# A change to a kernel

A Trainium2 kernel in raw Bass. Each change is traced through the code before it is run; then its result is given, and at the end why.

## The inputs

From the reference program:

~~~python
kernel_name = 'mk_perceiver_d1_seqx_r4_9ce5fa'
~~~

The reference program's inputs, by name, type and shape:

~~~text
x: float32 [2, 256, 256]
ctx_1024: float32 [2, 4096, 256]
L0_xattn_Wq: float32 [256, 1024]
L0_xattn_bq: float32 [1024]
L0_xattn_Wk: float32 [256, 1024]
L0_xattn_bk: float32 [1024]
L0_xattn_Wv: float32 [256, 1024]
L0_xattn_bv: float32 [1024]
L0_xattn_Wo: float32 [1024, 256]
L0_xattn_bo: float32 [256]
L0_attn_W_q: float32 [256, 256]
L0_attn_W_k: float32 [256, 256]
L0_attn_W_v: float32 [256, 256]
L0_attn_W_o: float32 [256, 256]
L0_attn_W_down_kv: float32 [256, 64]
L0_attn_W_up_k: float32 [64, 256]
L0_attn_W_up_v: float32 [64, 256]
L0_ffn_w_gate: float32 [704, 256]
L0_ffn_w_up: float32 [704, 256]
L0_ffn_w_down: float32 [256, 704]
~~~

## The kernel

This version passes the check below. Parts that the changes do not touch are left out, as marked.

~~~python
from contextlib import ExitStack
import concourse.bass as bass
from concourse import mybir
ALU = mybir.AluOpType
ACT = mybir.ActivationFunctionType
AX = mybir.AxisListType
F32 = mybir.dt.float32
F32R = mybir.dt.float32r
P = 128
class Tail:
    def __init__(self, st, nc, ctxT_hi, ctxT_lo, D, DL, F, S):
        KT, QT, FT = D // P, S // P, (F + P - 1) // P
        room = 2 * ctxT_hi.shape[1] * ctxT_hi.shape[2]
        def take(name, shape):
# ... lines 15 to 19 left out
            return st.enter_context(nc.sbuf_tensor(name, [P] + shape, F32))
# ... lines 21 to 27 left out
        self.rel, self.relf, self.decay = (take(name, [QT, S]) for name in ("sa_rel", "sa_relf", "sa_decay"))
        self.hm = take("sa_hm", [8])
        take("ctx_rest", [room])
        sem = lambda name: st.enter_context(nc.semaphore(name))
        self.w_in = [sem(f"sa_w{i}") for i in range(7)]
        self.wg_in, self.wu_in, self.wd_in, self.zero_ok = sem("ff_wg"), sem("ff_wu"), sem("ff_wd"), sem("ff_zero")
        self.const, self.masks = sem("sa_const"), sem("sa_masks")
        self.decay_ok, self.kv_ok = sem("sa_decay_ok"), sem("sa_kv_ok")
        self.kvT_ps, self.kvT_ok, self.wc_ps, self.wc_ok = (sem(n) for n in ("sa_kvT_ps", "sa_kvT_ok", "sa_wc_ps",
                                                                              "sa_wc_ok"))
def cross_attention(nc, x, ctx, Wq, bq, Wk, bk, Wv, bv, Wo, bo, ident, y, ctxT_hi, ctxT_lo, tail, W_q, W_k, W_v, W_o,
                    W_down_kv, W_up_k, W_up_v, w_gate, w_up, w_down):
    B, S, D = x.shape
    CTX = ctx.shape[1]
    KT = D // P
    HD = 64
    H = Wq.shape[1] // HD
    QT = S // P
    CH = 1024
    NCH = CTX // CH
    PIECE = 512
    NP = CTX // PIECE
    GH = 4
# ... lines 51 to 58 left out
    KRING = 2
    VRING = 7
    ORING = 5
    PRING = 3
    SCALE = float(HD) ** -0.5
    EPS = 1e-5
    FIRST = 4
    assert TB == GH and STEPS == 16 and QT == 2
    with ExitStack() as st:
        def ps(name, shape):
            return st.enter_context(nc.psum_tensor(name, shape, F32))
        def tile(name, shape, dt=F32):
            return st.enter_context(nc.sbuf_tensor(name, shape, dt))
        def sem(name):
            return st.enter_context(nc.semaphore(name))
        psS = ps("psS", [P, QT, CH])
        psT = ps("psT", [P, 2, 512])
        psO = ps("psO", [P, 512])
        psW = ps("psW", [P, 512])
        kT = tile("kT", [P, KRING, 2, 2, PIECE], F32R)
# ... lines 79 to 84 left out
        oT = tile("oT", [P, GH, ORING, S])
# ... lines 86 to 96 left out
        negm = tile("negm", [P, 2, GH, QT, NCH])
        lsum = tile("lsum", [P, 2, GH, QT, NCH])
# ... lines 99 to 106 left out
        on = tile("on", [P, QT, GD])
# ... lines 108 to 121 left out
        s_x, s_bias = sem("s_x"), sem("s_bias")
        staged = [sem(f"staged{i}") for i in range(FIRST)]
        cst_in = sem("cst_in")
        raw_k, raw_v, raw_q, wo_in = sem("raw_k"), sem("raw_v"), sem("raw_q"), sem("wo_in")
        ident_ok, const_ok, bq8_ok = sem("ident_ok"), sem("const_ok"), sem("bq8_ok")
        ln_step, sd_ok, xn_ok, xnT_ps, xnT_h, xnT_l = (sem(f"ln{i}") for i in range(6))
        prep_ps, prep_h, prep_l = sem("prep_ps"), sem("prep_h"), sem("prep_l")
        k_ps, kraw_ok, khi_ok, k_split = sem("k_ps"), sem("kraw_ok"), sem("khi_ok"), sem("k_split")
        v_ps, v_hi, v_lo = sem("v_ps"), sem("v_hi"), sem("v_lo")
        wk_ok, wv_ok, wq_ok = sem("wk_ok"), sem("wv_ok"), sem("wq_ok")
        q_ps, qraw_ok, q_ok = sem("q_ps"), sem("qraw_ok"), sem("q_ok")
        s_ok, max_ok, exp_ok = sem("s_ok"), sem("max_ok"), sem("exp_ok")
        t_ok, ph_ok, pl_ok, av_ok, oc_ok = (sem(i) for i in ("t_ok", "ph_ok", "pl_ok", "av_ok", "oc_ok"))
        negM_ok, dif_ok, edif_ok, le_ok, L_ok, rL_ok, wts_ok = (
            sem(i) for i in ("negM_ok", "dif_ok", "edif_ok", "le_ok", "L_ok", "rL_ok", "wts_ok"))
        post_ps, comb = sem("post_ps"), sem("comb")
        o2_ps, o2_ok, y_ps, y_ok = sem("o2_ps"), sem("o2_ok"), sem("y_ps"), sem("y_ok")
        bo_in, bo_ok, part = sem("bo_in"), sem("bo_ok"), sem("part")
# ... lines 140 to 162 left out
        def _(sp):
            rows = lambda w, g: w.rearrange("(t p) n -> p t n", p=P)[:, :, cols(g)]
            def load_k(g):
                wait(sp, wq_ok, 2 * (g + 1) if g else 0)
                sp.dma_start(wraw[:, 1, :, :], rows(Wk, g)).then_inc(raw_k, 16)
            def load_q(g):
# ... lines 169 to 171 left out
                sp.dma_start(wraw[:, 1, :, :], rows(Wq, g)).then_inc(raw_q, 16)
            def load_v(g):
                wait(sp, wv_ok, 2 * g)
                sp.dma_start(wraw[:, 0, :, :], rows(Wv, g)).then_inc(raw_v, 16)
# ... lines 176 to 228 left out
            DL, F = W_down_kv.shape[1], w_gate.shape[0]
# ... lines 230 to 237 left out
            sp.dma_start(tail.wdn[:, :, :], w_down.rearrange("(t p) f -> p t f", p=P)).then_inc(tail.wd_in, 16)
        @block.gpsimd
        def _(pool):
# ... lines 241 to 245 left out
            def split_w(g, slot, w_s, raw, done):
                wait(pool, raw, 16 * (g + 1))
                src = wraw[:, slot, :, :]
                pool.tensor_copy(w_s[:, 0, :, :], src).then_inc(done, 1)
# ... lines 250 to 253 left out
            def split_q(g, p):
# ... lines 255 to 264 left out
                for half in range(2):
                    own, other = slice(HD * half, HD * half + HD), slice(HD - HD * half, 2 * HD - HD * half)
                    wait(pool, q_ok, n + 4)
                    pool.tensor_tensor(q_lo[other, 1, p, :], qraw[own, p, :], q_hi[own, 0, p, :].bitcast(F32),
                                       ALU.subtract).then_inc(q_ok, 1)
                wait(pool, q_ok, n + 6)
            def split_piece(m):
# ... lines 272 to 276 left out
                for h in range(2):
                    own = slice(HD * h, HD * h + HD)
                    pool.tensor_copy(kT[half, m // 2 % KRING, h, 0, :], raw[own, :]).then_inc(k_split, 1)
                    pool.tensor_tensor(kT[half, m // 2 % KRING, h, 1, :], raw[own, :], khi[own, :].bitcast(F32),
                                       ALU.subtract).then_inc(k_split, 1)
# ... lines 282 to 291 left out
            for n in range(N - LEAD):
# ... lines 293 to 304 left out
                if n == FIRST + KT * FIRST:
                    wait(pool, bo_in, 16)
                    wait(pool, xn_ok, B * QT)
                    pool.tensor_tensor(y[:, :, :], y[:, :, :], cst[:, 0, :].unsqueeze(1).to_broadcast([P, B * QT, D]),
                                       ALU.add).then_inc(bo_ok, 1)
                split_piece(n + LEAD)
            def add_out(g, k):
# ... lines 312 to 318 left out
                pool.tensor_tensor(oweighed[:, 0, :], oweighed[:, 0, :], oweighed[:, 1, :], ALU.add).then_inc(part, 1)
                wait(pool, part, 2 * k + 2)
                pool.tensor_tensor(on[:, qt, h * HD:(h + 1) * HD], oweighed[:, 0, 0:HD], oweighed[:, 0, HD:2 * HD],
                                   ALU.add).then_inc(comb, 1)
# ... lines 323 to 325 left out
            pool.memset(tail.win[:, :, tail.win.shape[2] - 1, :], 0.0).then_inc(tail.zero_ok, 1)
            pool.memset(tail.hm[:, :], 1.0).then_inc(tail.const, 1)
# ... lines 328 to 343 left out
        def _(pe):
            mm = pe.matmul
            def scores(n):
                g, c, h = place(n)
                if n % 2 == 0:
                    wait(pe, k_split, 4 * (n + 2))
                if c == 0:
                    wait(pe, q_ok, 6 * (2 * g + h // 2 + 1))
                for qt in range(QT):
                    wait(pe, exp_ok, 2 * (n - 1) + qt + 1)
                    for i, (q, part) in enumerate(((q_hi, 0), (q_lo, 0), (q_hi, 1))):
                        for half in range(2):
                            rows = slice(HD * half, HD * half + HD)
                            last = mm(psS[:, qt, half * PIECE:(half + 1) * PIECE], q[rows, (h + half) % 2, h // 2, qt * P:(qt + 1) * P],
                                      kT[rows, n // 2 % KRING, h % 2, part, :], start=(i == 0), stop=(i == 2))
                    last.then_inc(s_ok, 1)
            def turn(n, t):
                if t == 0:
                    wait(pe, exp_ok, 2 * n + 2)
# ... lines 363 to 369 left out
            def values(n, t):
# ... lines 371 to 377 left out
                for k in range(2):
                    w = v[:, unit % VRING, k, h, :, :].rearrange("p a d -> p (a d)")
                    at = (4 * n + t) % PRING
# ... lines 381 to 383 left out
                last.then_inc(av_ok, 1)
# ... lines 385 to 476 left out
            scores(0)
            pe.wait_ge(prep_l, 8)
            def bank_free(n):
                if n == 0:
                    pe.wait_ge(qraw_ok, 2)
                elif prep_unit(n - 1) is not None:
# ... lines 483 to 485 left out
            for n in range(N):
                g, k = n // STEPS, n % STEPS
                if n + 1 < N:
                    scores(n + 1)
# ... lines 490 to 492 left out
                elif k == 8 and g >= 1:
                    turn_o(g - 1)
                elif k == 9 and g >= 1:
                    project_o(g - 1)
                elif k in (13, 15) and g + 1 < GP:
                    project_q(g + 1, (k - 13) // 2, psW[:, 0:S])
                elif k >= 13 and g + 1 == GP:
# ... lines 500 to 503 left out
                if n + LEAD < N:
                    if k < 8 and g >= 1:
                        wait(pe, comb, 16 * (g - 1) + 2 * k + 1)
                    elif k == 8 and g >= 1:
                        wait(pe, o2_ok, 2 * g)
                    elif k == 9 and g >= 1:
                        wait(pe, y_ok, g)
                    elif k in (13, 15) and g + 1 < GP:
# ... lines 512 to 518 left out
                early = prep_unit(n) is not None
# ... lines 520 to 530 left out
                if u is not None:
# ... lines 532 to 536 left out
            pe.wait_ge(exp_ok, 2 * N)
# ... lines 538 to 547 left out
            for kt in range(KT):
                for half in range(KT):
                    last = mm(bank_T[1][:, kt * HD:(kt + 1) * HD], tail.wkvT[:, half, kt * P:(kt + 1) * P],
# ... lines 551 to 555 left out
        def _(act):
            def exp(n, qt):
                g, c, h = place(n)
                wait(act, max_ok, 2 * n + qt + 1)
                wait(act, t_ok, 4 * n if qt else 4 * (n - 1))
                act.activation(prob[:, prob_slot(n, qt), :], psS[:, qt, :], ACT.Exp,
                               bias=negm[:, g % 2, h, qt, c:c + 1],
                               accum_out=lsum[:, g % 2, h, qt, c:c + 1]).then_inc(exp_ok, 1)
            def k_raw(m, src):
# ... lines 565 to 567 left out
                dst = raw_of[m] if m < FIRST else kraw[:, :]
                pair = m // STEPS % QUADS * 2 + m % GH // 2
                act.activation(dst, src, ACT.Identity, bias=bkT[:, pair:pair + 1]).then_inc(kraw_ok, 1)
            def v_high(m, src):
                wait(act, v_ps, m + 1)
                if m >= VRING:
                    old = m - VRING
                    wait(act, av_ok, 4 * (old // GH * GH + GH - 1) + old % GH + 1)
                act.activation(v[:, m % VRING, :, :, 0, :], src.rearrange("p (k h d) -> p k h d", k=2, h=GH),
                               ACT.Copy).then_inc(v_hi, 1)
            def q_raw(g, p, src):
# ... lines 579 to 581 left out
                act.activation(qraw[:, p, :], src, ACT.Identity, bias=bqT[:, pair:pair + 1]).then_inc(qraw_ok, 1)
            def prep_high(u, src):
                half, keys = unit_at(u)
                wait(act, prep_ps, u + 1)
                act.activation(ctxT_hi[:, half, keys], src, ACT.Copy).then_inc(prep_h, 1)
            def p_high(n, t):
                i = 4 * n + t
                wait(act, t_ok, i + 1)
                wait(act, av_ok, i - PRING + 1)
                act.activation(pT_hi[:, i % PRING, :], psT[:, t % 2, :], ACT.Copy).then_inc(ph_ok, 1)
            def o_out(g):
                wait(act, o2_ps, g + 1)
                for half in range(2):
                    pair = g % QUADS * 2 + half
                    act.activation(o2T[:, half, :], psW[:, half * S:(half + 1) * S], ACT.Identity,
# ... lines 597 to 606 left out
            k_raw(0, psO[:, :])
# ... lines 608 to 614 left out
            for p in range(2):
                q_raw(0, p, (psO, psW)[p][:, 0:S])
# ... lines 617 to 622 left out
            for n in range(N):
# ... lines 624 to 627 left out
                elif k in (13, 15) and g + 1 < GP:
                    q_raw(g + 1, (k - 13) // 2, psW[:, 0:S])
# ... lines 630 to 647 left out
                wait(act, av_ok, 4 * n + 4)
                if c == 1:
                    wait(act, post_ps, 8 * (g - 1) + 2 * h + 2)
                act.activation(oT[:, h, out_slot(g, c), :], psO[:, 0:S], ACT.Copy).then_inc(oc_ok, 1)
                if prep_unit(n) is not None:
# ... lines 653 to 660 left out
            act.activation(tail.decay[:, :, :], tail.rel[:, :, :], ACT.Copy, scale=float(D) ** -0.5).then_inc(tail.decay_ok, 1)
# ... lines 662 to 664 left out
            act.activation(tail.wc[:, :, :].rearrange("p t n -> p (t n)"), bank_T[1][:, 0:KT * HD], ACT.Copy)\
# ... lines 666 to 668 left out
        def _(dve):
            def maximum(n, qt):
                g, c, h = place(n)
                wait(dve, s_ok, 2 * n + qt + 1)
                dve.tensor_reduce(negm[:, g % 2, h, qt, c:c + 1], psS[:, qt, :], AX.X, ALU.max, negate=True)\
                   .then_inc(max_ok, 1)
            def p_low(n, t):
                i = 4 * n + t
                wait(dve, ph_ok, i + 1)
                dve.tensor_tensor(pT_lo[:, i % PRING, :], psT[:, t % 2, :], pT_hi[:, i % PRING, :].bitcast(F32),
                                  ALU.subtract).then_inc(pl_ok, 1)
            def v_low(m, src):
                wait(dve, v_hi, m + 1)
                dve.tensor_tensor(v[:, m % VRING, :, :, 1, :], src.rearrange("p (k h d) -> p k h d", k=2, h=GH),
                                  v[:, m % VRING, :, :, 0, :].bitcast(F32), ALU.subtract).then_inc(v_lo, 1)
            def prep_low(u, src):
                half, keys = unit_at(u)
                wait(dve, prep_h, u + 1)
                dve.tensor_tensor(ctxT_lo[:, half, keys], src, ctxT_hi[:, half, keys].bitcast(F32), ALU.subtract)\
                   .then_inc(prep_l, 1)
            wide = lambda a: a[:, :].unsqueeze(2).to_broadcast([P, GH * QT, NCH])
            def weigh_max(g):
                own = lambda a: flat4(a[:, g % 2, :, :, :])
                wait(dve, max_ok, 2 * STEPS * (g + 1))
                dve.tensor_reduce(negM[:, :], own(negm), AX.X, ALU.min).then_inc(negM_ok, 1)
                wait(dve, negM_ok, g + 1)
                dve.tensor_tensor(flat4(dif[:, :, :, :]), wide(negM), own(negm), ALU.subtract).then_inc(dif_ok, 1)
            def weigh_end(g):
                own = lambda a: flat4(a[:, g % 2, :, :, :])
                wait(dve, edif_ok, g + 1)
                wait(dve, exp_ok, 2 * STEPS * (g + 1))
                dve.tensor_tensor(flat4(le[:, :, :, :]), flat4(edif[:, :, :, :]), own(lsum), ALU.mult).then_inc(le_ok, 1)
                wait(dve, le_ok, g + 1)
                dve.tensor_reduce(L[:, :], flat4(le[:, :, :, :]), AX.X, ALU.add).then_inc(L_ok, 1)
                wait(dve, L_ok, g + 1)
                dve.reciprocal(rL[:, :], L[:, :]).then_inc(rL_ok, 1)
                wait(dve, rL_ok, g + 1)
                wait(dve, comb, 16 * g)
                dve.tensor_tensor(flat4(wts[:, :, :, :]), flat4(edif[:, :, :, :]), wide(rL), ALU.mult).then_inc(wts_ok, 1)
            last_group = GP - 1
            def head_max(h):
                own = negm[:, last_group % 2, h, :, :]
                wait(dve, max_ok, 2 * (STEPS * last_group + 12 + h) + 2)
                dve.tensor_reduce(negM[:, QT * h:QT * h + QT], own, AX.X, ALU.min).then_inc(negM_ok, 1)
                wait(dve, negM_ok, GP + h)
                dve.tensor_tensor(dif[:, h, :, :], negM[:, QT * h:QT * h + QT].unsqueeze(2).to_broadcast([P, QT, NCH]),
                                  own, ALU.subtract).then_inc(dif_ok, 1)
            def head_end(h):
                pair = slice(QT * h, QT * h + QT)
                wait(dve, edif_ok, GP + h)
                wait(dve, exp_ok, 2 * (STEPS * last_group + 12 + h) + 2)
                dve.tensor_tensor(le[:, h, :, :], edif[:, h, :, :], lsum[:, last_group % 2, h, :, :], ALU.mult)\
                   .then_inc(le_ok, 1)
                wait(dve, le_ok, GP + h)
                dve.tensor_reduce(L[:, pair], le[:, h, :, :], AX.X, ALU.add).then_inc(L_ok, 1)
                wait(dve, L_ok, GP + h)
                dve.reciprocal(rL[:, pair], L[:, pair]).then_inc(rL_ok, 1)
                wait(dve, rL_ok, GP + h)
                dve.tensor_tensor(wts[:, h, :, :], edif[:, h, :, :],
                                  rL[:, pair].unsqueeze(2).to_broadcast([P, QT, NCH]), ALU.mult).then_inc(wts_ok, 1)
            def weigh_out(g, k, src):
# ... lines 730 to 733 left out
                elif k == 0:
                    wait(dve, wts_ok, g + 1)
                wait(dve, comb, 16 * g + 2 * k)
                dve.tensor_tensor(oweighed[:, :, :], src.rearrange("p (c d) -> p c d", c=NCH),
                                  wts[:, h, qt, :].unsqueeze(2).to_broadcast([P, NCH, 2 * HD]), ALU.mult)\
                   .then_inc(comb, 1)
            def add_out(g, k):
# ... lines 741 to 744 left out
                dve.tensor_reduce(on[:, qt, h * HD:(h + 1) * HD],
                                  oweighed[:, :, :].rearrange("p c (a d) -> p d (c a)", a=2), AX.X, ALU.add)\
                   .then_inc(comb, 1)
            def add_y(g):
# ... lines 749 to 752 left out
                rows = y[:, b * QT:(b + 1) * QT, :].rearrange("p q d -> p (q d)")
                dve.tensor_tensor(rows, psW[:, :], rows, ALU.add).then_inc(y_ok, 1)
# ... lines 755 to 761 left out
            dve.reciprocal(sd[:, :], sd[:, :]).then_inc(sd_ok, 1)
            dve.wait_ge(sd_ok, 2)
            for r in range(B * QT):
                dve.tensor_scalar(xn[:, r, :], y[:, r, :], mv[:, r, 0:1], sd[:, r:r + 1], ALU.subtract, ALU.mult)\
                   .then_inc(xn_ok, 1)
            for kt in range(KT):
                dve.wait_ge(xnT_h, kt + 1)
                dve.tensor_tensor(xnT_lo[:, kt, :], bank_S[kt], xnT_hi[:, kt, :].bitcast(F32), ALU.subtract)\
# ... lines 770 to 773 left out
            dve.tensor_scalar(bqT[:, :], bqT[:, :], SCALE, None, ALU.mult).then_inc(bq8_ok, 1)
# ... lines 775 to 784 left out
            for n in range(N):
# ... lines 786 to 790 left out
                elif k == 9 and g >= 1:
                    add_y(g - 1)
                elif k >= 13 and g + 1 == GP:
# ... lines 794 to 814 left out
                if prep_unit(n) is not None:
# ... lines 816 to 820 left out
def self_attention_and_ffn(nc, tail, W_down_kv, w_gate, ident, y, out):
    D = W_down_kv.shape[0]
    KT = D // P
    R = y.shape[1]
    QT = 2
    B = R // QT
    S = QT * P
    H = 16
    HD = D // H
    HPT = P // HD
    DL = W_down_kv.shape[1]
    EPS = 1e-5
    U = B * H
    F = w_gate.shape[0]
    BLOCK = 16
    FT = (F + P - 1) // P
    FH = FT // 2
    LASTF = F - (FT - 1) * P
    WCH = FH * D
    DCH = F
# ... lines 841 to 847 stand in the diff
            return st.enter_context(nc.psum_tensor(name, shape, F32))
        def tile(name, shape, dt=F32):
# ... lines 850 to 857 stand in the diff
        w_in, wg_in, wu_in, wd_in, masks = tail.w_in, tail.wg_in, tail.wu_in, tail.wd_in, tail.masks
        decay_ok, wc_ok = tail.decay_ok, tail.wc_ok
        xn = tile("sa_xn", [P, R, D])
        xnT = tile("sa_xnT", [P, KT, R * P])
        latT = tile("sa_latT", [DL, R * P])
# ... lines 863 to 869 stand in the diff
        rl = tile("sa_rl", [P, B, QT, H])
        pr = tile("sa_p", [P, 2, QT, S])
        pT = tile("sa_pT", [P, 2, KT, S])
        o = tile("sa_o", [P, R, D])
        oT = tile("sa_oT", [P, KT, R * P])
        bnst = tile("sa_bn", [P, 6])
        mv = tile("sa_mv", [P, R, 2])
        sd = tile("sa_sd", [P, R])
# ... lines 878 to 887 stand in the diff
        hh = tile("ff_h", [P, 2, F])
        hT = tile("ff_hT", [P, 2, FT, P])
        res = tile("ff_res", [P, R, D])
        fa = tile("ff_a", [P, F])
        fm = tile("ff_m", [P, F])
# ... lines 893 to 903 stand in the diff
        gu_ps, eg_ok, gu_free = sem("ff_gu"), sem("ff_eg"), sem("ff_gufree")
        hT_ps, hT_ok, d_ps, res_ok, stored = (sem(n) for n in ("ff_hTps", "ff_hTok", "ff_dps", "ff_res", "ff_out"))
# ... lines 906 to 912 stand in the diff
        plan = [("x", 0), ("x", 1), ("lat", 0), ("q", 0), ("q", 1), ("k", 0), ("k", 1), ("v", 0), ("v", 1)]
        at = {key: n for n, key in enumerate(plan)}
        def weight_rows(c):
# ... lines 916 to 928 stand in the diff
            for r in range(R):
                sp.wait_ge(res_ok, r + 1)
                sp.dma_start(out.rearrange("b (t p) d -> p (b t) d", p=P)[:, r, :], res[:, r, :]).then_inc(stored, 16)
            sp.wait_ge(stored, 16 * R)
# ... lines 933 to 938 stand in the diff
            def step(key, emit):
                n = at[key]
                if n >= 2:
                    pe.wait_ge(proj_ok, n - 1)
                emit(psP[:, n % 2, :]).then_inc(proj_ps, 1)
            def turn_x(kt):
                def emit(dst):
                    for r in range(R):
                        last = pe.transpose(dst[:, r * P:(r + 1) * P], xn[:, r, kt * P:(kt + 1) * P], ident[:, :])
                    return last
                return emit
            def product(pairs):
                def emit(dst):
                    for i, (a, b) in enumerate(pairs):
                        last = mm(dst[0:a.shape[1], 0:b.shape[1]], a, b, start=(i == 0),
# ... lines 954 to 956 left out
            def rows_of_v(half):
                def emit(dst):
                    for j in range(2):
                        r = 2 * half + j
                        last = mm(dst[:, j * D:(j + 1) * D], latT[:, r * P:(r + 1) * P], wu[:, 1, :],
# ... lines 962 to 964 left out
            cols = lambda d: slice(d * P, (d + 1) * P)
            pe.wait_ge(xn_ok, R)
            for kt in range(KT):
                step(("x", kt), turn_x(kt))
            pe.wait_ge(proj_ok, at[("x", 1)] + 1)
            pe.wait_ge(wc_ok, 1)
            step(("lat", 0), product([(wc[:, kt, :], xnT[:, kt, :]) for kt in range(KT)]))
            pe.wait_ge(w_in[2], 16)
            for d in range(KT):
                step(("q", d), product([(w[:, 2, kt, cols(d)], xnT[:, kt, :]) for kt in range(KT)]))
            pe.wait_ge(w_in[5], 16)
            pe.wait_ge(w_in[6], 16)
            pe.wait_ge(proj_ok, at[("lat", 0)] + 1)
            for d in range(KT):
# ... lines 979 to 996 stand in the diff
                if u >= 2:
                    pe.wait_ge(pT_ok, u - 1)
                for kt in range(KT):
                    for qt in range(QT):
                        last = pe.transpose(psT[:, u % 2, kt, qt * P:(qt + 1) * P],
# ... lines 1002 to 1010 stand in the diff
                        last = mm(psO[:, b, qt, h * HD:(h + 1) * HD], pT[:, u % 2, kt, qt * P:(qt + 1) * P],
                                  vr[:, b * KT + kt, h * HD:(h + 1) * HD], start=(kt == 0), stop=(kt == KT - 1))
# ... lines 1013 to 1024 stand in the diff
                        j = FH * (c % 2) + k
                        last = pe.transpose(dst[:, k * P:k * P + rows_of(j)],
                                            win[0:rows_of(j), c // 2, j, kt * P:(kt + 1) * P],
                                            ident[0:rows_of(j), 0:rows_of(j)])
                else:
                    for k in range(FH):
                        j = FH * (n % 2) + k
                        last = pe.transpose(dst[0:rows_of(j), k * P:(k + 1) * P],
# ... lines 1033 to 1040 stand in the diff
                    turn_w(turns_at(i))
                if i >= 3:
                    values(i - 3)
            pe.wait_ge(wt_ok, NG)
            pe.wait_ge(w_in[3], 16)
            for kt in range(KT):
                pe.wait_ge(on_ok, R)
                for r in range(R):
                    last = pe.transpose(psP[:, kt, r * P:(r + 1) * P], o[:, r, kt * P:(kt + 1) * P], ident[:, :])
                last.then_inc(out_ps, 1)
            pe.wait_ge(out_ok, KT)
            for half in range(2):
# ... lines 1053 to 1059 stand in the diff
                pe.wait_ge(xq_ok, half + 1)
                for kt in range(KT):
                    for j in range(2):
                        r = 2 * half + j
                        last = pe.transpose(psX[:, half, (KT * kt + j) * P:(KT * kt + j + 1) * P],
                                            xnf[:, r, kt * P:(kt + 1) * P], ident[:, :])
                last.then_inc(xt_ps, 1)
            def gate_up(r):
                pe.wait_ge(xt_ok, r // 2 + 1)
                if r == 0:
                    pe.wait_ge(x1_ok, 2)
                else:
                    pe.wait_ge(gu_free, r)
                for m, dst in enumerate((psG, psU)):
                    for c0, c1 in ((0, 512), (512, F)):
                        for kt in range(KT):
                            last = mm(dst[:, c0:c1], xqT[:, kt, r * P:(r + 1) * P], wgT[:, m, kt, c0:c1],
                                      start=(kt == 0), stop=(kt == KT - 1))
                last.then_inc(gu_ps, 1)
            def down(r):
# ... lines 1080 to 1092 left out
                for j in range(FT):
                    last = mm(psD[:, r % 2, 0, :], hT[0:rows_of(j), r % 2, j, :], wdT[0:rows_of(j), j, :],
# ... lines 1095 to 1099 left out
            for r in range(R):
                if r + 1 < R:
# ... lines 1102 to 1104 left out
        def _(act):
            act.wait_ge(stat_ok, 2 * R)
            act.wait_ge(eps_ok, 1)
            act.activation(sd[:, :], mv[:, :, 1], ACT.Sqrt, bias=epst[:, 0:1]).then_inc(sd_ok, 1)
            def copy_out(key, dst, width=512, rows=P):
                n = at[key]
                act.wait_ge(proj_ps, n + 1)
                act.activation(dst, psP[0:rows, n % 2, 0:width], ACT.Copy).then_inc(proj_ok, 1)
            for kt in range(KT):
                copy_out(("x", kt), xnT[:, kt, :])
            copy_out(("lat", 0), latT[:, :], rows=DL)
            for d in range(KT):
                copy_out(("q", d), qT[:, d, :])
            for d in range(KT):
                copy_out(("k", d), kT[:, d, :])
            for half in range(2):
# ... lines 1121 to 1127 stand in the diff
                    width = min(F, (j0 + FH) * P) - j0 * P
                    act.activation(wgT[:, c // 2, n % 2, j0 * P:j0 * P + width], src[:, 0:width], ACT.Copy)\
                       .then_inc(wt_ok, 1)
                elif n % 2 == 0:
                    act.activation(wdT[:, 0:FH, (c - 4) * P:(c - 3) * P],
                                   src[:, 0:FH * P].rearrange("p (j d) -> p j d", j=FH), ACT.Copy).then_inc(wt_ok, 1)
                else:
                    act.activation(wdT[:, FH:FT - 1, (c - 4) * P:(c - 3) * P],
                                   src[:, 0:(FH - 1) * P].rearrange("p (j d) -> p j d", j=FH - 1), ACT.Copy)
                    act.activation(wdT[0:LASTF, FT - 1, (c - 4) * P:(c - 3) * P],
                                   src[0:LASTF, (FH - 1) * P:FH * P], ACT.Copy).then_inc(wt_ok, 1)
            for u in range(U + 2):
# ... lines 1140 to 1146 stand in the diff
                    for qt in range(QT):
                        act.activation(pr[:, u % 2, qt, :], sd_[:, u % 2, qt, :], ACT.Exp,
                                       bias=negm[:, u, qt:qt + 1], accum_out=lsum[:, b, qt, h:h + 1])\
                           .then_inc(exp_ok, 1)
                if u >= 2:
                    n = u - 2
                    act.wait_ge(t_ok, n + 1)
                    if n >= 2:
                        act.wait_ge(av_ok, n - 1)
                    act.activation(pT[:, n % 2, :, :], psT[:, n % 2, :, :], ACT.Copy).then_inc(pT_ok, 1)
            for kt in range(KT):
                act.wait_ge(out_ps, kt + 1)
                act.activation(oT[:, kt, :], psP[:, kt, :], ACT.Copy).then_inc(out_ok, 1)
# ... lines 1160 to 1169 left out
            for r in range(R + 1):
                if r < R:
# ... lines 1172 to 1189 left out
        @block.vector
        def _(dve):
            for r in range(R):
                if r:
                    dve.wait_ge(stat_ok, 2 * r)
                dve.bn_stats(bnst[:, :], y[:, r, :]).then_inc(stat_ok, 1)
                dve.wait_ge(stat_ok, 2 * r + 1)
                dve.bn_aggr(mv[:, r, :], bnst[:, :]).then_inc(stat_ok, 1)
            dve.wait_ge(sd_ok, 1)
            dve.reciprocal(sd[:, :], sd[:, :]).then_inc(sd_ok, 1)
            dve.wait_ge(sd_ok, 2)
            for r in range(R):
# ... lines 1202 to 1211 stand in the diff
                width = src.shape[1]
                nb = width // BLOCK
                blocks = lambda t: t.rearrange("p (n k) -> p n k", k=BLOCK)
                wide = lambda t: t[:, 0:nb].unsqueeze(2).to_broadcast([P, nb, BLOCK])
                a, m, amax, rs = a[:, 0:width], m[:, 0:width], amax[:, 0:nb], rs[:, 0:nb]
                if op == 0:
                    dve.tensor_reduce(amax, blocks(src), AX.X, ALU.max, apply_absolute_value=True).then_inc(done, 1)
                elif op == 1:
                    dve.tensor_scalar(amax, amax, 1.0 / 6.0, 1e-12, ALU.mult, ALU.max).then_inc(done, 1)
                elif op == 2:
                    dve.tensor_scalar(rs, amax, 1.0 + 2.0 ** -23, None, ALU.mult).then_inc(done, 1)
                elif op == 3:
                    dve.reciprocal(rs, rs).then_inc(done, 1)
                elif op == 4:
                    dve.tensor_tensor(blocks(a), blocks(src), wide(rs), ALU.mult).then_inc(done, 1)
                elif op == 5:
                    dve.tensor_scalar(m.bitcast(I32), a.bitcast(I32), 0x7F800000, None, ALU.bitwise_and)\
                       .then_inc(done, 1)
                elif op == 6:
                    dve.tensor_scalar(m, m, 1.0, 1.5 * 2.0 ** 22, ALU.max, ALU.mult).then_inc(done, 1)
                elif op == 7:
                    dve.tensor_tensor(a, a, m, ALU.add).then_inc(done, 1)
                elif op == 8:
# ... lines 1235 to 1276 stand in the diff
                    dve.wait_ge(chain, links[0])
                links[0] += 1
            def quantize_now(src):
                for op in range(OPS - 1):
                    linked()
                    quantize(op, src, fa, fm, famax, frs, chain)
                dve.wait_ge(chain, links[0])
            def normalize(half):
                for r in (2 * half, 2 * half + 1):
                    dve.wait_ge(x1_ok, half + 1)
                    if r:
                        dve.wait_ge(fstat_ok, 2 * r)
# ... lines 1289 to 1291 left out
            def quantize_x(half):
                pair = slice(2 * half, 2 * half + 2)
                dve.wait_ge(fsd_ok, 2)
                dve.reciprocal(sd[:, pair], sd[:, pair]).then_inc(fsd_ok, 1)
                dve.wait_ge(fsd_ok, 3 + half)
                for r in (2 * half, 2 * half + 1):
                    dve.tensor_scalar(xnf[:, r, :], y[:, r, :], mv[:, r, 0:1], sd[:, r:r + 1], ALU.subtract, ALU.mult)\
                       .then_inc(fxn_ok, 1)
                dve.wait_ge(fxn_ok, 2 * half + 2)
                src = xnf[:, pair, :].rearrange("p a d -> p (a d)")
                quantize_now(src)
                quantize(OPS - 1, src, fa, fm, famax, frs, xq_ok)
# ... lines 1304 to 1308 left out
            def finish(r):
                dve.wait_ge(d_ps, r + 1)
                dve.tensor_tensor(res[:, r, :], psD[:, r % 2, 0, :], y[:, r, :], ALU.add).then_inc(res_ok, 1)
            for r in range(R):
# ... lines 1313 to 1317 left out
                dve.tensor_tensor(hh[:, i, :], psU[:, 0:F], e, ALU.mult).then_inc(gu_free, 1)
                dve.wait_ge(gu_free, r + 1)
                quantize_now(hh[:, i, :])
                quantize(OPS - 1, hh[:, i, :], fa, fm, famax, frs, hq_ok)
# ... lines 1322 to 1324 left out
            finish(R - 1)
def perceiver_layer(nc, x, ctx, xWq, xbq, xWk, xbk, xWv, xbv, xWo, xbo, W_q, W_k, W_v, W_o, W_down_kv, W_up_k,
                    W_up_v, w_gate, w_up, w_down, out):
    B, S, D = x.shape
    CTX, DL, F = ctx.shape[1], W_down_kv.shape[1], w_gate.shape[0]
    with ExitStack() as st:
        ident = st.enter_context(nc.sbuf_tensor("ident", [P, P], F32))
        y = st.enter_context(nc.sbuf_tensor("y", [P, B * S // P, D], F32))
# ... lines 1333 to 1335 left out
        tail = Tail(st, nc, ctxT_hi, ctxT_lo, D, DL, F, S)
# ... lines 1337 to 1342 left out
def kernel(**inputs):
# ... lines 1344 to 1349 left out
    for name in _INS:
        a = _np.ascontiguousarray(inputs[name])
        arrays[f"in_{name}_dram"] = a
        args.append(nc.dram_tensor(f"in_{name}_dram", a.shape, _mybir.dt.from_np(a.dtype), kind="ExternalInput").ap())
    shape = inputs["x"].shape
    args.append(nc.dram_tensor("out_0_dram", shape, _mybir.dt.float32, kind="ExternalOutput").ap())
# ... lines 1356 to 1358 left out
~~~

## The check

Each version is built for the chip and then run in the instruction-level simulator with its race detector on. The run must end, and the outputs must be finite and agree with the reference within bounds. A version can fail by a data race, a semaphore race, a deadlock, NaN or inf, wrong values, a read of memory that it has not written, or a refusal by the build. The simulator fills memory that was never written with NaN and refuses most reads of bytes that still belong to an earlier tile. The race detector takes semaphore waits and drains, with what follows from them, as order. Queue order serves between TensorE's matmuls and transposes, except in the row-tile case below; on another engine it does not order a compute instruction's write after an earlier compute instruction's read, whatever the distance. It also counts as data races, when nothing orders them, two engines on one PSUM bank and 32-partition quadrant, reads included; two matmuls from different row tiles of one tiling mode into one bank and quadrant; and two Pool instructions in which different Q7 cores both read or both write the same 16 partitions, the cores being counted from each operand's start partition. A wait on an engine's compute instruction covers its earlier compute instructions. Most reads of SBUF or PSUM bytes last written under another tensor's name are refused, padding included.

## Change 1, to the kernel above

~~~diff
--- before.py
+++ after.py
@@ -841,7 +841,8 @@
     CHUNKS = 6
     OPS = 10
     NG = 12
-    WPU = 2
+    CHUNK_AT = (0, 4, 9, 13, 18, 22)
+    HEADS = (0, 2, 1, 3, 4, 6, 5, 7, 8, 10, 9, 11, 12, 14, 13, 15)
     rows_of = lambda j: min(P, F - j * P)
     with ExitStack() as st:
         def ps(name, shape):
@@ -850,8 +851,7 @@
             return st.enter_context(nc.sbuf_tensor(name, shape, dt))
         def sem(name):
             return st.enter_context(nc.semaphore(name))
-        psP = ps("saP", [P, 2, 512])
-        psS = ps("saS", [P, 2, QT, S])
+        psQ = ps("saQ", [P, 4, 512])
         psT = ps("saT", [P, 2, KT, S])
         psO = ps("saO", [P, B, QT, D])
         w, wc, wu, hm, decay, win, wdn = tail.w, tail.wc, tail.wu[0:DL, :, :], tail.hm[:, :], tail.decay[:, :, :], tail.win, tail.wdn
@@ -863,7 +863,9 @@
         kT = tile("sa_kT", [P, KT, R * P])
         vr = tile("sa_v", [P, R, D])
         qT = tile("sa_qT", [P, KT, R * P])
-        qm = tile("sa_qm", [P, H, R * P])
+        qm = tile("sa_qm", [P, 2, KT, R * P])
+        parity = tile("sa_parity", [P, 2])
+        top = tile("sa_top", [P, U, QT])
         sd_ = tile("sa_s", [P, 2, QT, S])
         negm = tile("sa_negm", [P, U, QT])
         lsum = tile("sa_l", [P, B, QT, H])
@@ -878,10 +880,10 @@
         epst = tile("sa_eps", [P, 1])
         wgT = tile("ff_wgT", [P, 2, KT, F])
         wdT = tile("ff_wdT", [P, FT, D])
-        wa = tile("ff_wa", [P, WCH])
-        wm = tile("ff_wm", [P, WCH])
-        wamax = tile("ff_wamax", [P, WCH // BLOCK])
-        wrs = tile("ff_wrs", [P, WCH // BLOCK])
+        wa = tile("ff_wa", [P, 2, WCH])
+        wm = tile("ff_wm", [P, 2, WCH])
+        wamax = tile("ff_wamax", [P, 2, WCH // BLOCK])
+        wrs = tile("ff_wrs", [P, 2, WCH // BLOCK])
         xnf = tile("ff_xn", [P, R, D])
         xqT = tile("ff_xqT", [P, KT, R * P])
         eg = tile("ff_eg", [P, 2, F])
@@ -893,11 +895,13 @@
         famax = tile("ff_amax", [P, F // BLOCK])
         spare = tile("ff_spare", [P, 1])
         frs = tile("ff_rs", [P, F // BLOCK])
+        psP = psQ[:, 2:4, :]
+        banks = [psQ[:, i, :].rearrange("p (q s) -> p q s", q=QT) for i in range(4)]
         psG = psT[:, :, :, :].rearrange("p a b c -> p (a b c)")
-        psU = psS[:, :, :, :].rearrange("p a b c -> p (a b c)")
+        psU = psQ[:, 0:2, :].rearrange("p a b -> p (a b)")
         psX = psP
         psD = psO
-        wq, wt_ps, wt_ok = sem("ff_wq"), sem("ff_wt_ps"), sem("ff_wt_ok")
+        wq, wp, wt_ps, wt_ok = sem("ff_wq"), sem("ff_wp"), sem("ff_wt_ps"), sem("ff_wt_ok")
         fstat_ok, fsd_ok, fxn_ok = sem("ff_stat"), sem("ff_sdok"), sem("ff_xnok")
         chain, xq_ok, hq_ok = sem("ff_chain"), sem("ff_xq"), sem("ff_hq")
         xt_ps, xt_ok = sem("ff_xt_ps"), sem("ff_xt_ok")
@@ -906,7 +910,7 @@
         eps_ok = sem("sa_eps_ok")
         x1_ok, stat_ok, sd_ok, xn_ok = sem("sa_x1"), sem("sa_stat"), sem("sa_sdok"), sem("sa_xnok")
         proj_ps, proj_ok = sem("sa_proj_ps"), sem("sa_proj_ok")
-        qm_ok = sem("sa_qm_ok")
+        qm_ok, parity_ok, top_ok = sem("sa_qm_ok"), sem("sa_parity_ok"), sem("sa_top_ok")
         s_ok, sd_done, max_ok, exp_ok = sem("sa_s_ok"), sem("sa_sd"), sem("sa_max"), sem("sa_exp")
         t_ok, pT_ok, av_ok = sem("sa_t"), sem("sa_pTok"), sem("sa_av")
         rl_ok, on_ok, out_ps, out_ok = sem("sa_rlok"), sem("sa_on"), sem("sa_out_ps"), sem("sa_out")
@@ -916,13 +920,14 @@
             if c < 4:
                 return win[:, c // 2, FH * (c % 2):FH * (c % 2) + FH, :].rearrange("p j d -> p (j d)")
             return wdn[:, c - 4, :]
-        def quantized_at(c):
-            return OPS * (c + 1)
         def turns_at(i):
             for c in range(CHUNKS):
-                if i in (5 * c + 7, 5 * c + 8):
-                    return 2 * c + i - (5 * c + 7)
+                if i in (CHUNK_AT[c] + 8, CHUNK_AT[c] + 9):
+                    return 2 * c + i - (CHUNK_AT[c] + 8)
             return None
+        SECOND = min(turns_at(i) for i in range(H + 3, U + 3) if turns_at(i) is not None)
+        def turned_w(n):
+            return psO[:, 0 if n >= SECOND else 1, :, :].rearrange("p a b -> p (a b)")
         block = st.enter_context(nc.Block())
         @block.sync
         def _(sp):
@@ -933,6 +938,21 @@
         @block.gpsimd
         def _(pool):
             pool.memset(epst[:, :], EPS).then_inc(eps_ok, 1)
+            blocks = lambda t: t.rearrange("p (n k) -> p n k", k=BLOCK)
+            for c in range(CHUNKS):
+                src = weight_rows(c)
+                width = src.shape[1]
+                nb = width // BLOCK
+                wide = lambda t: t[:, c % 2, 0:nb].unsqueeze(2).to_broadcast([P, nb, BLOCK])
+                a, m = wa[:, c % 2, 0:width], wm[:, c % 2, 0:width]
+                pool.wait_ge(wq, 6 * c + 4)
+                pool.tensor_tensor(blocks(a), blocks(src), wide(wrs), ALU.mult).then_inc(wp, 1)
+                pool.wait_ge(wq, 6 * c + 6)
+                pool.tensor_tensor(a, a, m, ALU.add).then_inc(wp, 1)
+                pool.wait_ge(wp, 4 * c + 2)
+                pool.tensor_tensor(a, a, m, ALU.subtract).then_inc(wp, 1)
+                pool.wait_ge(wp, 4 * c + 3)
+                pool.tensor_tensor(blocks(src), blocks(a), wide(wamax), ALU.mult).then_inc(wp, 1)
         @block.tensor
         def _(pe):
             mm = pe.matmul
@@ -979,18 +999,21 @@
                 step(("k", d), product([(wu[:, 0, cols(d)], latT[:, :])]))
             for half in range(2):
                 step(("v", half), rows_of_v(half))
-            def scores(u):
-                b, h = u // H, u % H
-                if u == 0:
-                    pe.wait_ge(proj_ok, at[("k", 1)] + 1)
-                if b == 0:
-                    pe.wait_ge(qm_ok, h + 1)
-                if u >= 2:
-                    pe.wait_ge(sd_done, u - 1)
+            def scores(p):
+                if p == 0:
+                    pe.wait_ge(proj_ok, len(plan))
+                if p in (0, H // 4):
+                    pe.wait_ge(qm_ok, 4 if p else 2)
+                if p >= 2:
+                    pe.wait_ge(top_ok, 4 * p - 4)
                 for qt in range(QT):
-                    r = b * QT + qt
-                    last = mm(psS[:, u % 2, qt, :], qm[:, h, r * P:(r + 1) * P],
-                              kT[:, h // HPT, b * S:(b + 1) * S], start=True, stop=True)
+                    for u in (2 * p, 2 * p + 1):
+                        b, h = u // H, HEADS[u % H]
+                        r = b * QT + qt
+                        at = h % HPT // 2 * 2 * HD
+                        rows = slice(at, at + 2 * HD)
+                        last = mm(banks[u % 4][:, qt, :], qm[rows, h % 2, h // HPT, r * P:(r + 1) * P],
+                                  kT[rows, h // HPT, b * S:(b + 1) * S], start=True, stop=True)
                 last.then_inc(s_ok, 1)
             def turn(u):
                 pe.wait_ge(exp_ok, 2 * (u + 1))
@@ -1002,9 +1025,7 @@
                                             pr[:, u % 2, qt, kt * P:(kt + 1) * P], ident[:, :])
                 last.then_inc(t_ok, 1)
             def values(u):
-                b, h = u // H, u % H
-                if u == 0:
-                    pe.wait_ge(proj_ok, len(plan))
+                b, h = u // H, HEADS[u % H]
                 pe.wait_ge(pT_ok, u + 1)
                 for qt in range(QT):
                     for kt in range(KT):
@@ -1013,12 +1034,12 @@
                 last.then_inc(av_ok, 1)
             def turn_w(n):
                 c = n // 2
-                dst = psP[:, n % 2, :]
-                if n < 2:
-                    pe.wait_ge(proj_ok, len(plan))
-                pe.wait_ge(wq, quantized_at(c))
-                if n >= 2:
-                    pe.wait_ge(wt_ok, n - 1)
+                dst = turned_w(n)
+                if n == SECOND:
+                    pe.wait_ge(on_ok, QT)
+                pe.wait_ge(wp, 4 * (c + 1))
+                if n >= 1:
+                    pe.wait_ge(wt_ok, n)
                 if c < 4:
                     kt = n % 2
                     for k in range(FH):
@@ -1033,8 +1054,8 @@
                                             wdn[:, c - 4, j * P:j * P + rows_of(j)], ident[:, :])
                 last.then_inc(wt_ps, 1)
             for i in range(U + 3):
-                if i < U:
-                    scores(i)
+                if i % 2 == 0 and i < U:
+                    scores(i // 2)
                 if 2 <= i < U + 2:
                     turn(i - 2)
                 if turns_at(i) is not None:
@@ -1053,7 +1074,7 @@
                 for j in range(2):
                     r = 2 * half + j
                     for kt in range(KT):
-                        last = mm(psS[:, half, j, :], oT[:, kt, r * P:(r + 1) * P], w[:, 3, kt, :],
+                        last = mm(banks[half][:, j, :], oT[:, kt, r * P:(r + 1) * P], w[:, 3, kt, :],
                                   start=(kt == 0), stop=(kt == KT - 1))
                 last.then_inc(out_ps, 1)
             def turn_xq(half):
@@ -1121,7 +1142,7 @@
                 copy_out(("v", half), vr[:, 2 * half:2 * half + 2, :].rearrange("p a d -> p (a d)"))
             def weight_out(n):
                 c = n // 2
-                src = psP[:, n % 2, :]
+                src = turned_w(n)
                 act.wait_ge(wt_ps, n + 1)
                 if c < 4:
                     j0 = FH * (c % 2)
@@ -1140,7 +1161,7 @@
                 if turns_at(u) is not None:
                     weight_out(turns_at(u))
                 if u < U:
-                    b, h = u // H, u % H
+                    b, h = u // H, HEADS[u % H]
                     act.wait_ge(max_ok, u + 1)
                     if u >= 2:
                         act.wait_ge(t_ok, u - 1)
@@ -1202,10 +1223,13 @@
                 dve.tensor_scalar(xn[:, r, :], y[:, r, :], mv[:, r, 0:1], sd[:, r:r + 1], ALU.subtract, ALU.mult)\
                    .then_inc(xn_ok, 1)
             dve.wait_ge(masks, 2)
-            for h in range(H):
-                dve.wait_ge(proj_ok, at[("q", h // HPT)] + 1)
-                dve.tensor_scalar(qm[:, h, :], qT[:, h // HPT, :], hm[:, h % HPT:h % HPT + 1], None, ALU.mult)\
-                   .then_inc(qm_ok, 1)
+            dve.tensor_reduce(parity[:, :], hm.rearrange("p (a b) -> p b a", b=2), AX.X, ALU.add).then_inc(parity_ok, 1)
+            dve.wait_ge(parity_ok, 1)
+            for kt in range(KT):
+                dve.wait_ge(proj_ok, at[("q", kt)] + 1)
+                for odd in range(2):
+                    dve.tensor_scalar(qm[:, odd, kt, :], qT[:, kt, :], parity[:, odd:odd + 1], None, ALU.mult)\
+                       .then_inc(qm_ok, 1)
             dve.wait_ge(decay_ok, 3)
             I32 = mybir.dt.int32
             def quantize(op, src, a, m, amax, rs, done):
@@ -1235,42 +1259,52 @@
                     dve.tensor_tensor(a, a, m, ALU.subtract).then_inc(done, 1)
                 else:
                     dve.tensor_tensor(blocks(src), blocks(a), wide(amax), ALU.mult).then_inc(done, 1)
-            def weight_op(i):
-                c, op = i // OPS, i % OPS
-                if i == 0:
-                    dve.wait_ge(wg_in, 32)
-                if i == 2 * OPS:
-                    dve.wait_ge(wu_in, 32)
-                if i == 4 * OPS:
-                    dve.wait_ge(wd_in, 16)
-                if i:
-                    dve.wait_ge(wq, i)
-                quantize(op, weight_rows(c), wa, wm, wamax, wrs, wq)
+            def weight_op(c, op):
+                if op == 0 and c % 2 == 0:
+                    dve.wait_ge((wg_in, wu_in, wd_in)[c // 2], 16 if c == 4 else 32)
+                if op == 0 and c >= 2:
+                    dve.wait_ge(wp, 4 * (c - 1))
+                elif op == 5:
+                    dve.wait_ge(wp, 4 * c + 1)
+                elif op > 0:
+                    dve.wait_ge(wq, 6 * c + min(op, 5))
+                i = c % 2
+                quantize(op, weight_rows(c), wa[:, i, :], wm[:, i, :], wamax[:, i, :], wrs[:, i, :], wq)
+            def normalized(b):
+                dve.wait_ge(exp_ok, 2 * H * (b + 1))
+                dve.reciprocal(rl[:, b, :, :], lsum[:, b, :, :]).then_inc(rl_ok, 1)
+                dve.wait_ge(rl_ok, b + 1)
+                dve.wait_ge(av_ok, H * (b + 1))
+                for qt in range(QT):
+                    heads = lambda a: a.rearrange("p (h d) -> p h d", h=H)
+                    dve.tensor_tensor(heads(o[:, b * QT + qt, :]), heads(psO[:, b, qt, :]),
+                                      rl[:, b, qt, :].unsqueeze(2).to_broadcast([P, H, HD]), ALU.mult).then_inc(on_ok, 1)
             for u in range(U):
-                for i in range(WPU * u, min(WPU * u + WPU, CHUNKS * OPS)):
-                    weight_op(i)
-                dve.wait_ge(s_ok, u + 1)
+                for c in range(CHUNKS):
+                    if u == CHUNK_AT[c]:
+                        weight_op(c, 0)
+                    elif u == CHUNK_AT[c] + 1:
+                        for op in (1, 2, 3):
+                            weight_op(c, op)
+                    elif u == CHUNK_AT[c] + 3:
+                        for op in (5, 6):
+                            weight_op(c, op)
+                if u == H + 3:
+                    normalized(0)
+                dve.wait_ge(s_ok, u // 2 + 1)
                 if u >= 2:
                     dve.wait_ge(exp_ok, 2 * (u - 1))
-                dve.tensor_tensor(sd_[:, u % 2, :, :], psS[:, u % 2, :, :], decay[:, :, :], ALU.mult)\
-                   .then_inc(sd_done, 1)
-                dve.wait_ge(sd_done, u + 1)
-                dve.tensor_reduce(negm[:, u, :], sd_[:, u % 2, :, :], AX.X, ALU.max, negate=True)\
-                   .then_inc(max_ok, 1)
-            dve.wait_ge(exp_ok, 2 * U)
-            dve.reciprocal(rl[:, :, :, :], lsum[:, :, :, :]).then_inc(rl_ok, 1)
-            dve.wait_ge(rl_ok, 1)
-            dve.wait_ge(av_ok, U)
-            for r in range(R):
-                b, qt = r // QT, r % QT
-                heads = lambda a: a.rearrange("p (h d) -> p h d", h=H)
-                dve.tensor_tensor(heads(o[:, r, :]), heads(psO[:, b, qt, :]),
-                                  rl[:, b, qt, :].unsqueeze(2).to_broadcast([P, H, HD]), ALU.mult)\
-                   .then_inc(on_ok, 1)
+                for qt in range(QT):
+                    out = dve.tensor_tensor_reduce(sd_[:, u % 2, qt, :], banks[u % 4][:, qt, :], decay[:, qt, :], 1.0,
+                                                   -3.0e38, ALU.mult, ALU.max, top[:, u, qt:qt + 1])
+                    out.then_inc(top_ok, 1)
+                dve.wait_ge(top_ok, 2 * u + 2)
+                dve.tensor_scalar(negm[:, u, :], top[:, u, :], -1.0, None, ALU.mult).then_inc(max_ok, 1)
+            normalized(1)
             for half in range(2):
                 dve.wait_ge(out_ps, KT + half + 1)
                 rows = y[:, 2 * half:2 * half + 2, :]
-                dve.tensor_tensor(rows, psS[:, half, :, :], rows, ALU.add).then_inc(x1_ok, 1)
+                dve.tensor_tensor(rows, banks[half], rows, ALU.add).then_inc(x1_ok, 1)
             links = [0]
             def linked():
                 if links[0]:
~~~

### Trace

1. Hunks in order, with D=256, KT=2, H=16, HD=16, HPT=8, S=256, QT=2, B=2, R=4, U=32 from the shape use (psO and psT are two banks each).
 - Constants: `CHUNK_AT`, `HEADS` replace `WPU`.
 - PSUM: `psP` and `psS` become `psQ` (4 banks).
 - SBUF: `qm` shrinks, `parity` and `top` are new.
 - `wa`, `wm`, `wamax`, `wrs` get two slots.
 - Views: `psP`=banks 2,3; `banks[i]`; `psU`=banks 0,1. Semaphore `wp`.
 - Semaphores `parity_ok`, `top_ok`.
 - `turns_at`, `SECOND`, `turned_w`: weight transposes move to psO.
 - Pool: ops 4, 7, 8, 9 of each weight chunk.
 - PE: `scores(p)` in pairs with 32-row operands; `values` permuted; `turn_w` waits; loop; output projection bank.
 - ACT: `weight_out` source, head permutation.
 - DVE: parity masks, `weight_op`, `normalized(b)`, fused multiply and max, residual add.

2. Space. `psQ` [P,4,512] is 4 banks; with psT 2 and psO 2 the total is 8, the PSUM size. In SBUF `qm` goes from 16·512·4 = 32768 B to 8192 B, while `wa` and `wm` add 3072 B each (if WCH is 768) and `wamax`, `wrs`, `top` a few hundred. The sum falls.

3. Names. `at = h % HPT // 2 * 2 * HD` is local to `scores`. Does it break a closure use of the dictionary `at`? `scores` now waits on `len(plan)` and never indexes the dictionary; `step` is a separate function. `out = dve.tensor_tensor_reduce(...)` is local to the Vector function, and the output AP is used in the sync function. Both close.

4. Masks. `hm.rearrange("p (a b) -> p b a", b=2)` reduced over a gives parity[p,b] = sum of hm[p,2a+b], that is 1 when the partition's head has parity b. The wait on `masks` precedes it and `parity_ok` 1 precedes its use as a pointer scalar. For head h the rows start at h%8//2·32: h=2 → 32:64 holds heads 2 and 3, and `qm[..., h % 2, ...]` zeroes the other. h=14: kt 1, rows 96:128, even mask. Dot products are the same as with the one-head mask. `HEADS` is a permutation of 0..15, used alike in `scores`, `values` and the `lsum` column; `negm`, `sd_`, `top` stay by u.

5. `qm_ok`: p=0 waits 2 (both parities of kt 0). p=4 is u=8,9, heads 8 and 10, kt 1, and waits 4 = `H // 4` hit. Pairs 0..3 use heads 0..7 only. kT is covered by `proj_ok` 9.

6. Row tiles. K=32 operands at 0, 32, 64, 96 are row tiles of one mode, and the Trainium skill's PSUM page says two row tiles may not write one bank × quadrant at once. Do two meet? p=0: u=0 (head 0, rows 0) to bank 0; u=1 (head 2, rows 32) to bank 1. p=1: heads 1, 3 to banks 2, 3. p=2: head 4, rows 64, bank 0 again. It waits `top_ok` 4·2−4 = 4, and u=0,1 give 2 each, so Vector has read both after `s_ok` 1. The last pair p=15 waits 56 = units 0..27, freeing banks 2,3 last used by u=26,27. Both qt of one u share one row tile. Pairs p and p−1 lie in disjoint banks, so PE writes and Vector reads do not collide. Closed by `pe.wait_ge(top_ok, 4 * p - 4)`.

7. Banks 2,3 from the projections: u=2,3 write them at p=1, after p=0 waited `proj_ok` ≥ 9, every copy-out. `values` and `turn_w` lose their own waits; both come later on the PE queue than that wait.

8. Weight turns. CHUNK_AT+8,+9 gives i = 8,9; 12,13; 17,18; 21,22; 26,27; 30,31 for n = 0..11. `SECOND` = first in i≥19, i=21, n=6. So n=0..5 use psO bank 1 and n=6..11 bank 0.
 Does ACT still read bank 1 when `values(16)` writes it at i=19? `values(16)` waits `pT_ok` 17, from the copy n=16 in ACT's trip u=18. In that trip `weight_out(5)` stands earlier, and a wait on an engine's compute instruction covers its earlier compute instructions. Ordered.
 n=6 at i=21 writes bank 0: `values(15)` was at i=18, and Vector's reads end at `on_ok` 2, which is awaited. Each n≥1 waits `wt_ok` n, so the single bank is free. Batch-1 values write bank 1 only, and no values group is left open across the change.

9. Pool and Vector counts. Vector increments `wq` for ops 0,1,2,3,5,6: 6c+1..6c+6. Pool op 4 waits 6c+4, gives wp 4c+1; Vector op 5 waits 4c+1, gives 6c+5; op 6 waits 6c+5 (`min(op, 5)`), gives 6c+6; Pool op 7 waits 6c+6; ops 8, 9 wait 4c+2, 4c+3. Chunk c=2 op 0 reuses slot 0 after wp 4, chunk 0's last step; c=5 waits 16, chunk 3 done. Pool's rewrite of `a` in chunk c follows Vector's op 5 of c−2, since it had waited `wq` 6(c−2)+6. Op 9 overwrites the source only after ops 0 and 4 have read it. The arithmetic is the listed quantizer's, in fp32 on both engines.
 All Pool operands are SBUF and start at partition 0, so each Q7 core stays on its own 16 partitions. The weight load waits sit in Vector's op 0 for c=0,2,4, reaching Pool through `wq`.

10. Deadlock, first trips. PE i=2: scores(1), turn(0) needs exp 0, max of u=0, s_ok 1. i=3: values(0) needs pT 0, ACT u=2, max_ok 3, s_ok 2 from i=2. i=4: scores(2) needs units 0,1. Vector u=4 needs s_ok 3, given at i=4.
 i=8: turn_w(0) needs wp 4; Vector finished chunk 0's share at u=3, and Pool needs nothing else. ACT u=8 waits wt_ps 1, behind turn(6), which needs exp 6 only.
 Vector u=19: `normalized(0)` waits exp 32 and av 16. values(15) is at i=18, behind scores(9) (top_ok 32), turn(16) (exp of 16), turn_w(5) (wp 12, wt_ok 5) and pT 15 (ACT u=17). All need Vector units ≤ 17. PE's wait for `on_ok` at i=21 then resolves. Last: u=31 needs s_ok 16 at i=30, which needs units 0..27; turn_w(10) at i=30 needs wp 24, chunk 5 done on Vector at u=25. No cycle.

11. Fused op. `tensor_tensor_reduce(sd_, bank, decay, 1.0, -3.0e38, mult, max, top)` has one PSUM and one SBUF tensor input, legal by the Trainium skill's PSUM page. The argument order (scale, initial value, two ops, accumulator) reads coherently; the Trainium skill does not give this builder's signature. `top_ok` 2u+2 precedes `negm` = −top, the old negated max. `sd_` slot reuse waits `exp_ok` 2(u−1), and ACT's `max_ok` wait covers both reduce instructions.

12. After the loop. Output transposes write banks 2,3 after `on_ok` 4, which stands after Vector's unit 31. Banks 0,1 then take the projection; `psU` waits `x1_ok` 2. `normalized(1)` waits exp 64 and av 32 and reads psO bank 1, while bank 0 holds only turned weights. `rl_ok` 1 and 2 and `on_ok` 4 match their waits.

13. Weighing. No certain fault was found. The riskiest new access is the reuse of psO bank 1 by `values(16)` after `weight_out(5)`, closed by `pe.wait_ge(pT_ok, u + 1)`; next come the row tiles, closed by `top_ok`. The remaining doubt is the builder's handling of the fused reduce. The forecast is a pass.

Verdict before the run: it passes the check (chance of passing: 85 in 100).

### Result

The version passed the check. It also gave the right result on a Trainium2 chip.

## Why change 1 passed

A near version failed with a semaphore race:

~~~text
SemaphoreRace: Pool (I-18329) waits for semaphore $179 ff_wq >= 8, which can be met by Pool (I-18327) (incremented it to 8) and also by DVE (I-19420) (incremented it to 9): on hardware the wait may pass after either.
~~~

From that version to this one (the hunks that bear on the fault; 2 others are left out):

~~~diff
--- before.py
+++ after.py
@@ -902,5 +902,5 @@
         psX = psP
         psD = psO
-        wq, wt_ps, wt_ok = sem("ff_wq"), sem("ff_wt_ps"), sem("ff_wt_ok")
+        wq, wp, wt_ps, wt_ok = sem("ff_wq"), sem("ff_wp"), sem("ff_wt_ps"), sem("ff_wt_ok")
         fstat_ok, fsd_ok, fxn_ok = sem("ff_stat"), sem("ff_sdok"), sem("ff_xnok")
         chain, xq_ok, hq_ok = sem("ff_chain"), sem("ff_xq"), sem("ff_hq")
@@ -948,12 +946,12 @@
                 wide = lambda t: t[:, c % 2, 0:nb].unsqueeze(2).to_broadcast([P, nb, BLOCK])
                 a, m = wa[:, c % 2, 0:width], wm[:, c % 2, 0:width]
-                pool.wait_ge(wq, OPS * c + 4)
-                pool.tensor_tensor(blocks(a), blocks(src), wide(wrs), ALU.mult).then_inc(wq, 1)
-                pool.wait_ge(wq, OPS * c + 7)
-                pool.tensor_tensor(a, a, m, ALU.add).then_inc(wq, 1)
-                pool.wait_ge(wq, OPS * c + 8)
-                pool.tensor_tensor(a, a, m, ALU.subtract).then_inc(wq, 1)
-                pool.wait_ge(wq, OPS * c + 9)
-                pool.tensor_tensor(blocks(src), blocks(a), wide(wamax), ALU.mult).then_inc(wq, 1)
+                pool.wait_ge(wq, 6 * c + 4)
+                pool.tensor_tensor(blocks(a), blocks(src), wide(wrs), ALU.mult).then_inc(wp, 1)
+                pool.wait_ge(wq, 6 * c + 6)
+                pool.tensor_tensor(a, a, m, ALU.add).then_inc(wp, 1)
+                pool.wait_ge(wp, 4 * c + 2)
+                pool.tensor_tensor(a, a, m, ALU.subtract).then_inc(wp, 1)
+                pool.wait_ge(wp, 4 * c + 3)
+                pool.tensor_tensor(blocks(src), blocks(a), wide(wamax), ALU.mult).then_inc(wp, 1)
         @block.tensor
         def _(pe):
@@ -1266,7 +1264,9 @@
                     dve.wait_ge((wg_in, wu_in, wd_in)[c // 2], 16 if c == 4 else 32)
                 if op == 0 and c >= 2:
-                    dve.wait_ge(wq, OPS * (c - 1))
+                    dve.wait_ge(wp, 4 * (c - 1))
+                elif op == 5:
+                    dve.wait_ge(wp, 4 * c + 1)
                 elif op > 0:
-                    dve.wait_ge(wq, OPS * c + op)
+                    dve.wait_ge(wq, 6 * c + min(op, 5))
                 i = c % 2
                 quantize(op, weight_rows(c), wa[:, i, :], wm[:, i, :], wamax[:, i, :], wrs[:, i, :], wq)
~~~

Most exposed is the count handshake that splits each weight chunk between Vector (ops 0, 1, 2, 3, 5, 6) and Pool (ops 4, 7, 8, 9).

In the near version both engines incremented `wq`. Pool waited `OPS * c + 8`, which is 8 for chunk 0, meaning its own op 7. Vector's op 0 of chunk 1 has no semaphore wait in `weight_op`: `c >= 2` excludes it, and its load wait applies only to even c. So it could increment `wq` while Pool was still in chunk 0. The message shows this: Pool brought `ff_wq` to 8, DVE to 9, and the wait for 8 could be met by either. The DVE instruction is likely that op 0.

Here Pool's four operations end in `.then_inc(wp, 1)` and Vector's pass `wq`, so each semaphore has one incrementing engine. Pool's op 8 waits `wp` at `4 * c + 2`, reachable only by its own op 7. Vector running ahead into chunk 1 moves only `wq`. Slot reuse is held by `dve.wait_ge(wp, 4 * (c - 1))`.

The deciding rule comes from the message: a wait must not be satisfiable by different unordered increments. The near version on a chip: not run.

The trace in hindsight. Step 9 decided it: it recounted `wq` as 6c+1 to 6c+6 from Vector and `wp` from Pool. It did not ask whether two engines share a semaphore, and step 13 ranked psO reuse as the top risk.

Step 10 is false in "which needs exp 6 only": `turn(6)` also has `pe.wait_ge(pT_ok, u - 1)`, which is 5. ACT's trip 6 supplies that copy (n=4), so no cycle follows.

Step 2's 3072 B rested on an assumed `WCH`. Step 11 guessed the argument order of `tensor_tensor_reduce`; the passing run and the right result on the chip settle that doubt.

To carry over. When a serial chain is split over two engines that may run ahead into the next chunk, check that each awaited count can be reached only by the intended increments, for instance by giving each engine its own semaphore.
